# A change to a kernel

A Trainium2 kernel in raw Bass. Each change is traced through the code before it is run; then its result is given, and at the end why.

## The kernel

This version passes the check below.

~~~python
from contextlib import ExitStack
import concourse.bass as bass
import concourse.mybir as mybir
import numpy as np
F32 = mybir.dt.float32
F32R = mybir.dt.float32r
I32 = mybir.dt.int32
ALU = mybir.AluOpType
ACT = mybir.ActivationFunctionType
F, D, P = 32, 64, 128
BATCH, BLK = 2048, 512
NBLK = BATCH // BLK
TB = BLK // P
DUO = 2 * D
NPAIR = F * (F - 1) // 2
NM = F // 2
GROUPS = list(range(F - 2, -1, -1))
DUOS = [(i, m) for i in GROUPS for m in sorted(range((i + 1) // 2, NM), reverse=i == 0)]
NDUO = len(DUOS)
NUNIT = NDUO // 2
NQUAD = NDUO // 4
QCH = 16
NCH = NQUAD // QCH
NGRP = len(GROUPS)
FIRST = {i: next(d for d, (g, _) in enumerate(DUOS) if g == i) for i in GROUPS}
LAST = {i: max(d for d, (g, _) in enumerate(DUOS) if g == i) for i in GROUPS}
LAST_UNIT = {m: max(d for d, (_, k) in enumerate(DUOS) if k == m) // 2 for m in range(NM)}
NROWS = 4
NWRAW = 2
NPROD = 4
NLEFT = 3
NTWICE = 3
LAG = 4
W_AHEAD = 3
W_PART = 4 * QCH
def pair_index(i, j):
    return i * F - i * (i + 1) // 2 + (j - i - 1)
def halves(d):
    i, m = DUOS[d]
    return [pair_index(i, j) if j > i else None for j in (2 * m, 2 * m + 1)]
EMPTY = [d for d in range(NDUO) if halves(d)[0] is None]
def quad_runs(n):
    runs = []
    for c, p in enumerate(h for d in range(4 * n, 4 * n + 4) for h in halves(d)):
        if p is None:
            continue
        if runs and runs[-1][0] + runs[-1][2] == c and runs[-1][1] + runs[-1][2] == p:
            runs[-1][2] += 1
        else:
            runs.append([c, p, 1])
    return [(c * D, p, k) for c, p, k in runs]
def quad_spans(n):
    spans = []
    for c, _, k in quad_runs(n):
        if spans and spans[-1][1] == c:
            spans[-1][1] = c + k * D
        else:
            spans.append([c, c + k * D])
    return spans
def z_row(d):
    return d // (4 * QCH), 32 * (d % 4) + 2 * (d // 4 % QCH)
def twice_slots():
    slots, place = {}, 0
    for i in GROUPS:
        slots[i] = place % NTWICE
        place += 2 if i in (8, 5) else 1
    return slots
SLOT = twice_slots()
def before_in_ring(slots, order, x):
    at = order.index(x)
    for k in range(at - 1, at - 1 - len(order), -1):
        if slots[order[k]] == slots[x]:
            return (0 if k >= 0 else -1), order[k]
def block_steps():
    before = {d: [] for d in range(NDUO)}
    at = 0
    for i in GROUPS[2:]:
        _, user = before_in_ring(SLOT, GROUPS, i)
        free = FIRST[min(i + 2, F - 2)] if user != i + 2 else FIRST[i + 1]
        if i % 2 == 1:
            at_lo = min(at + 4, FIRST[i])
            before[at_lo].append(("lo", i // 2, 0))
            free = max(free, min(at_lo + 4, FIRST[i]))
        at = max(at, free)
        before[at].append(("f", i, 0))
        if i % 2 == 0 and i > 0:
            before[at].append(("x", i // 2 - 1, 0))
    for at, kind, v in ((4, "x", NM - 1), (6, "lo", NM - 1), (8, "f", F - 2), (8, "x", NM - 2),
                        (11, "lo", NM - 2), (13, "f", F - 3)):
        before[FIRST[0] + at].append((kind, v, 1))
    steps = []
    for d in range(NDUO):
        steps += before[d] + [("left", d, 0)]
        n, rest = divmod(d - 3 - LAG, 4)
        if rest == 0:
            steps.append(("sum", n % NQUAD, 0 if n >= 0 else -1))
    return steps
PROLOGUE = [("x", NM - 1, 0), ("lo", NM - 1, 0), ("f", F - 2, 0),
            ("x", NM - 2, 0), ("lo", NM - 2, 0), ("f", F - 3, 0)]
STEPS = block_steps()
def steps_of(first, last):
    steps = [s for s in STEPS if not (first and s[2] < 0) and not (last and s[2] > 0)]
    if last:
        steps += [(kind, v, 0) for kind, v, o in STEPS if o < 0]
    return (PROLOGUE if first else []) + steps
F_COUNT = {i: F - 1 - i for i in GROUPS}
X_COUNT = {m: NM - m for m in range(NM)}
def wait(engine, semaphore, value):
    if not isinstance(value, int) or value > 0:
        engine.wait_ge(semaphore, value)
def over_blocks(engine, body):
    body(0, True, False)
    with engine.Fori(1, NBLK - 1) as b:
        body(b, False, False)
    body(NBLK - 1, False, True)
def build(nc, t):
    H1, H2 = t["W_top2"].shape
    ND = t["dense_ctx"].shape[1]
    K1, K2 = H1 // P, H2 // P
    tables = [t[f"tbl_{f}"] for f in range(F)]
    w_top1 = t["W_top1"]
    z_dram = nc.dram_tensor("z_dram", (NBLK, P, NCH, BLK), F32, kind="Internal").ap()
    w1_dram = nc.dram_tensor("w1_dram", (P, NCH, H1), F32, kind="Internal").ap()
    with ExitStack() as ctx:
        sb = lambda name, shape, dt=F32: ctx.enter_context(nc.sbuf_tensor(name, shape, dt))
        ps = lambda name, shape: ctx.enter_context(nc.psum_tensor(name, shape, F32))
        sem = lambda name: ctx.enter_context(nc.semaphore(name))
        ident = sb("ident", [P, P])
        pick = sb("pick", [P, 64])
        w_raw = sb("w_raw", [P, NWRAW, 4 * DUO])
        xT = sb("xT", [P, NM, BLK])
        x_parts = sb("x_parts", [P, 2, BLK], F32R)
        x_twice = sb("x_twice", [P, NTWICE, 2, BLK], F32R)
        rows = sb("rows", [P, NROWS, TB, 2, D])
        prod = sb("prod", [P, NPROD, 2, BLK])
        z_out = sb("z_out", [P, BLK])
        ids_now = sb("ids_now", [P, TB, F], I32)
        with nc.sbuf_tensor("w_split_a", [P, W_PART, DUO], F32R) as w_a, \
                nc.sbuf_tensor("w_split_b", [P, NDUO - W_PART, DUO], F32R) as w_b:
            pass
        w1 = sb("w1", [P, NCH, H1])
        w2 = sb("w2", [P, K1, H2])
        w1d = sb("w1d", [ND, H1])
        w3 = sb("w3", [P, K2])
        b1 = sb("b1", [P, K1])
        b2 = sb("b2", [P, K2])
        dense = sb("dense", [P, BATCH // P, ND])
        zT = [sb(f"zT{b}", [P, NCH, BLK]) for b in range(NBLK)]
        h1T = sb("h1T", [P, 2, K1, BLK])
        h2T = sb("h2T", [P, 2, K2, BLK])
        denseT = sb("denseT", [ND, BATCH])
        y_sb = sb("y_sb", [1, BATCH])
        N_TOP_IN = 7
        def w_cols(d, a, e):
            part, d = (w_a, d) if d < W_PART else (w_b, d - W_PART)
            return part[:, :, :].rearrange("p d c -> p (d c)")[:, DUO * d + a:DUO * d + e]
        left = ps("left", [P, 2 * NLEFT, BLK])
        z_ps = ps("z_ps", [P, BLK])
        x_ps = ps("x_ps", [P, BLK])
        h1_ps, h2_ps, y_ps, d_ps = left[:, 0:2, :], left[:, 2:4, :], left[0:1, 4, :], x_ps[0:ND, :]
        ids_loaded = sem("ids_loaded")
        const_set = sem("const_set")
        consts = sem("consts")
        w_zeroed = sem("w_zeroed")
        rows_loaded = [sem(f"rows_loaded{r}") for r in range(NROWS)]
        w_loaded = [sem(f"w_loaded{r}") for r in range(NWRAW)]
        w_hi = sem("w_hi")
        w_ready = sem("w_ready")
        pairs_begun = sem("pairs_begun")
        x_in_psum = sem("x_in_psum")
        x_ready = sem("x_ready")
        x_hi = sem("x_hi")
        x_lo = sem("x_lo")
        f_ready = sem("f_ready")
        left_done = sem("left_done")
        prod_ready = sem("prod_ready")
        sum_done = sem("sum_done")
        z_copied = sem("z_copied")
        z_stored = sem("z_stored")
        w1_moved = sem("w1_moved")
        top_in = sem("top_in")
        zT_in = [sem(f"zT_in{b}") for b in range(NBLK)]
        d_in_psum = sem("d_in_psum")
        d_ready = sem("d_ready")
        h1_in_psum = sem("h1_in_psum")
        h1_ready = sem("h1_ready")
        h2_in_psum = sem("h2_in_psum")
        h2_ready = sem("h2_ready")
        y_in_psum = sem("y_in_psum")
        y_ready = sem("y_ready")
        y_out = sem("y_out")
        block = ctx.enter_context(nc.Block())
        @block.sync
        def _(sp):
            def store_z(b, c):
                sp.wait_ge(z_copied, NCH * b + c + 1)
                sp.dma_start(z_dram[b, :, c, :], z_out[:, :]).then_inc(z_stored, 16)
            for n in range(NQUAD):
                if n >= NWRAW:
                    sp.wait_ge(w_ready, n - NWRAW + 1)
                for c, p, k in quad_runs(n):
                    for half in (0, D):
                        sp.dma_start(w_raw[half:half + D, n % NWRAW, c:c + k * D].rearrange("d (p e) -> d p e", e=D),
                                     t["L0_rec_W"][p:p + k, :, :].rearrange("p d e -> d p e")).then_inc(w_loaded[n % NWRAW], 16)
                if n % QCH == 8 and n > QCH:
                    store_z(0, n // QCH - 1)
            store_z(0, NCH - 1)
            sp.wait_ge(w_zeroed, 1)
            zeros = w_cols(EMPTY[0], 0, D)[0:8, :].bitcast(F32)
            for c in range(NCH):
                for d in range(4 * QCH * c, 4 * QCH * (c + 1)):
                    _, r = z_row(d)
                    lower, upper = halves(d)
                    if lower is None:
                        sp.dma_start(w1_dram[r, c, :].rearrange("(a n) -> a n", n=D), zeros).then_inc(w1_moved, 16)
                        sp.dma_start(w1_dram[r + 1:r + 2, c, :], w_top1[upper:upper + 1, :]).then_inc(w1_moved, 16)
                    else:
                        sp.dma_start(w1_dram[r:r + 2, c, :], w_top1[lower:lower + 2, :]).then_inc(w1_moved, 16)
                store_z(1, c)
            with sp.Fori(2, NBLK - 1) as b:
                for c in range(NCH):
                    store_z(b, c)
            store_z(NBLK - 1, 0)
            sp.wait_ge(left_done, NDUO * (NBLK - 1) + W_PART)
            sp.wait_ge(w1_moved, 16 * (NDUO + len(EMPTY)))
            sp.wait_ge(z_stored, 16 * NCH * (NBLK - 1))
            sp.dma_start(w1[:, :, :], w1_dram[:, :, :]).then_inc(top_in, 16)
            sp.dma_start(w2[:, :, :], t["W_top2"].rearrange("(k p) n -> p k n", p=P)).then_inc(top_in, 16)
            sp.dma_start(w1d[:, :], w_top1[NPAIR:NPAIR + ND, :]).then_inc(top_in, 16)
            sp.dma_start(dense[:, :, :], t["dense_ctx"].rearrange("(t p) k -> p t k", p=P)).then_inc(top_in, 16)
            sp.dma_start(b1[:, :], t["b_top1"].rearrange("(k p) -> p k", p=P), allow_slow_non_contiguous=True).then_inc(top_in, 16)
            sp.dma_start(b2[:, :], t["b_top2"].rearrange("(k p) -> p k", p=P), allow_slow_non_contiguous=True).then_inc(top_in, 16)
            sp.dma_start(w3[:, :], t["W_top3"].rearrange("(k p) o -> p (k o)", p=P), allow_slow_non_contiguous=True).then_inc(top_in, 16)
            for b in range(2):
                sp.dma_start(zT[b][:, :, :], z_dram[b, :, :, :]).then_inc(zT_in[b], 16)
            for c in range(1, NCH - 1):
                store_z(NBLK - 1, c)
            sp.wait_ge(left_done, NDUO * NBLK)
            for b in range(2, NBLK - 1):
                sp.dma_start(zT[b][:, :, :], z_dram[b, :, :, :]).then_inc(zT_in[b], 16)
            store_z(NBLK - 1, NCH - 1)
            sp.wait_ge(z_stored, 16 * NCH * NBLK)
            sp.dma_start(zT[NBLK - 1][:, :, :], z_dram[NBLK - 1, :, :, :]).then_inc(zT_in[NBLK - 1], 16)
            sp.wait_ge(y_ready, NBLK)
            sp.dma_start(t["y"].rearrange("b o -> o b"), y_sb[:, :]).then_inc(y_out, 16)
            sp.wait_ge(y_out, 16)
        @block.gpsimd
        def _(pool):
            nc.gpsimd.memset(ident[:, :], 0.0).then_inc(const_set, 1)
            nc.gpsimd.memset(pick[:, :], 0.0).then_inc(const_set, 1)
            pool.wait_ge(const_set, 2)
            nc.gpsimd.affine_select(out=ident[:, :], in_=ident[:, :], compare_op=ALU.not_equal, fill=1.0,
                                    base=0, pattern=[[-1, P]], channel_multiplier=1).then_inc(consts, 1)
            pool.wait_ge(consts, 1)
            nc.gpsimd.memset(pick[0:D, 30:31], 1.0).then_inc(consts, 1)
            pool.wait_ge(consts, 2)
            nc.gpsimd.memset(pick[D:P, 31:32], 1.0).then_inc(consts, 1)
            ids = t["ids"].rearrange("(t p) f -> p t f", p=P)
            def body(b):
                for r in range(NROWS):
                    wait(pool, rows_loaded[r], 16 * 2 * TB * (NM // NROWS) * b)
                pool.dma_start(ids_now[:, :, :], ids[:, bass.ds(b * TB, TB), :]).then_inc(ids_loaded, 16)
                pool.wait_ge(ids_loaded, 16 * b + 16)
                for s in range(NM):
                    m = NM - 1 - s
                    r = s % NROWS
                    wait(pool, x_in_psum, NM * b + s - NROWS + 1)
                    pool.sem_inc(pairs_begun, 1)
                    for f in (2 * m + 1, 2 * m):
                        for k in range(TB):
                            pool.indirect_dma_start(
                                rows[:, r, k, f % 2, :], None, tables[f],
                                bass.IndirectOffsetOnAxis(ap=ids_now[:, k, f:f + 1], axis=0),
                            ).then_inc(rows_loaded[r], 16)
            body(0)
            with pool.Fori(1, NBLK) as b:
                body(b)
        @block.scalar
        def _(act):
            def split_w(n):
                loads = sum(2 * len(quad_runs(k)) for k in range(n % NWRAW, n + 1, NWRAW))
                act.wait_ge(w_loaded[n % NWRAW], 16 * loads)
                for a, e in quad_spans(n):
                    last = nc.scalar.activation(w_cols(4 * n, a, e), w_raw[:, n % NWRAW, a:e], ACT.Copy)
                last.then_inc(w_hi, 1)
            def body(b0, first, final):
                w_next = 0
                for kind, v, o in steps_of(first, final):
                    b = b0 + o
                    if first and kind == "left" and v % 4 == 0:
                        while w_next < min(NQUAD, v // 4 + W_AHEAD):
                            split_w(w_next)
                            w_next += 1
                    if kind == "x":
                        wait(act, x_in_psum, NM * b + X_COUNT[v])
                        wait(act, prod_ready, NUNIT * b - NUNIT + LAST_UNIT[v] + 1)
                        nc.scalar.activation(xT[:, v, :], x_ps[:, :], ACT.Copy).then_inc(x_ready, 1)
                        wait(act, f_ready, NGRP * b + F_COUNT.get(2 * v + 2, 0))
                        nc.scalar.activation(x_parts[:, 0, :], x_ps[:, :], ACT.Copy).then_inc(x_hi, 1)
                    if kind == "f":
                        wait(act, x_lo, NM * b + X_COUNT[v // 2])
                        ob, user = before_in_ring(SLOT, GROUPS, v)
                        wait(act, left_done, NDUO * (b + ob) + LAST[user] + 1)
                        parts = x_parts[D * (v % 2):D * (v % 2) + D, :, :]
                        nc.scalar.activation(x_twice[0:D, SLOT[v], :, :], parts, ACT.Copy)
                        nc.scalar.activation(x_twice[D:P, SLOT[v], :, :], parts, ACT.Copy).then_inc(f_ready, 1)
                    if kind == "sum" and v % QCH == QCH - 1:
                        c = v // QCH
                        wait(act, sum_done, NQUAD * b + v + 1)
                        wait(act, z_stored, 16 * (NCH * b + c))
                        nc.scalar.activation(z_out[:, :], z_ps[:, :], ACT.Copy).then_inc(z_copied, 1)
            over_blocks(act, body)
            for b in range(NBLK):
                act.wait_ge(d_in_psum, b + 1)
                nc.scalar.activation(denseT[:, b * BLK:(b + 1) * BLK], d_ps, ACT.Copy).then_inc(d_ready, 1)
            act.wait_ge(top_in, 16 * N_TOP_IN)
            for b in range(NBLK):
                for q in range(K1):
                    act.wait_ge(h1_in_psum, K1 * b + q + 1)
                    if b >= 2:
                        act.wait_ge(h2_in_psum, K2 * (b - 1))
                    nc.scalar.activation(h1T[:, b % 2, q, :], h1_ps[:, (K1 * b + q) % 2, :], ACT.Relu,
                                         bias=b1[:, q:q + 1]).then_inc(h1_ready, 1)
                for q in range(K2):
                    act.wait_ge(h2_in_psum, K2 * b + q + 1)
                    if b >= 2:
                        act.wait_ge(y_in_psum, b - 1)
                    nc.scalar.activation(h2T[:, b % 2, q, :], h2_ps[:, (K2 * b + q) % 2, :], ACT.Relu,
                                         bias=b2[:, q:q + 1]).then_inc(h2_ready, 1)
                act.wait_ge(y_in_psum, b + 1)
                nc.scalar.activation(y_sb[:, b * BLK:(b + 1) * BLK], y_ps, ACT.Copy).then_inc(y_ready, 1)
        @block.vector
        def _(dve):
            for d in EMPTY:
                last = nc.vector.memset(w_cols(d, 0, D).bitcast(F32), 0.0)
            last.then_inc(w_zeroed, 1)
            def split_w(n):
                dve.wait_ge(w_hi, n + 1)
                for a, e in quad_spans(n):
                    cols = w_cols(4 * n, a, e)[D:P, :]
                    last = nc.vector.tensor_tensor(cols, w_raw[D:P, n % NWRAW, a:e], cols, ALU.subtract)
                last.then_inc(w_ready, 1)
            def body(b0, first, final):
                w_next = 0
                for kind, v, o in steps_of(first, final):
                    b = b0 + o
                    if first and kind == "left" and v % 4 == 0:
                        while w_next < min(NQUAD, v // 4 + W_AHEAD):
                            split_w(w_next)
                            w_next += 1
                    if kind == "lo":
                        wait(dve, x_hi, NM * b + X_COUNT[v])
                        nc.vector.tensor_tensor(x_parts[:, 1, :], x_ps[:, :], x_parts[:, 0, :],
                                                ALU.subtract).then_inc(x_lo, 1)
                    if kind == "left" and v % 2 == 1:
                        u = v // 2
                        m0, m1 = DUOS[v - 1][1], DUOS[v][1]
                        wait(dve, left_done, NDUO * b + v + 1)
                        wait(dve, x_ready, NM * b + X_COUNT[min(m0, m1)])
                        wait(dve, sum_done, NQUAD * b + (u - NPROD) // 2 + 1)
                        if m0 == m1:
                            other = xT[:, m0:m0 + 1, :].to_broadcast([P, 2, BLK])
                        else:
                            step = m1 - m0
                            other = xT[:, m0:m1 + 1:step, :] if step > 0 else xT[:, m0:m1 - 1 if m1 else None:step, :]
                        nc.vector.tensor_tensor(prod[:, u % NPROD, :, :], left[:, 2 * (u % NLEFT):2 * (u % NLEFT) + 2, :],
                                                other, ALU.mult).then_inc(prod_ready, 1)
            over_blocks(dve, body)
        @block.tensor
        def _(pe):
            pe.wait_ge(consts, 3)
            def body(b0, first, final):
                for kind, v, o in steps_of(first, final):
                    b = b0 + o
                    if kind == "x":
                        s = NM - 1 - v
                        wait(pe, rows_loaded[s % NROWS], 16 * 2 * TB * (NM // NROWS * b + s // NROWS + 1))
                        wait(pe, x_ready, NM * b + X_COUNT[v] - 1)
                        wait(pe, x_lo, NM * b + X_COUNT[v] - 1)
                        for k in range(TB):
                            both = rows[:, s % NROWS, k, :, :].rearrange("p f d -> p (f d)")
                            last = nc.tensor.transpose(x_ps[:, k * P:(k + 1) * P], both, ident[:, :])
                        last.then_inc(x_in_psum, 1)
                    if kind == "left":
                        i, u = DUOS[v][0], v // 2
                        if v == FIRST[i]:
                            wait(pe, f_ready, NGRP * b + F_COUNT[i])
                        if first and v % 4 == 0:
                            pe.wait_ge(w_ready, v // 4 + 1)
                        if v % 2 == 0:
                            ob, user = before_in_ring([k % NLEFT for k in range(NUNIT)], list(range(NUNIT)), u)
                            wait(pe, prod_ready, NUNIT * (b + ob) + user + 1)
                        place = 2 * (u % NLEFT) + v % 2
                        for part in range(2):
                            last = nc.tensor.matmul(left[:, place, :], w_cols(v, 0, DUO),
                                                    x_twice[:, SLOT[i], part, :], start=part == 0, stop=part == 1)
                        last.then_inc(left_done, 1)
                    if kind == "sum":
                        wait(pe, prod_ready, NUNIT * b + 2 * v + 2)
                        k = v % QCH
                        if k == 0:
                            wait(pe, z_copied, NCH * b + v // QCH)
                        for q in range(4):
                            last = nc.tensor.matmul(z_ps[32 * q:32 * q + 32, :], pick[:, 30 - 2 * k:62 - 2 * k],
                                                    prod[:, (2 * v + q // 2) % NPROD, q % 2, :],
                                                    start=k == 0, stop=k == QCH - 1)
                        last.then_inc(sum_done, 1)
            over_blocks(pe, body)
            pe.wait_ge(top_in, 16 * N_TOP_IN)
            for b in range(NBLK):
                if b:
                    pe.wait_ge(d_ready, b)
                for k in range(TB):
                    last = nc.tensor.transpose(d_ps[:, k * P:(k + 1) * P], dense[:, TB * b + k, :], ident[:, :])
                last.then_inc(d_in_psum, 1)
            pe.wait_ge(d_ready, NBLK)
            for b in range(NBLK):
                pe.wait_ge(zT_in[b], 16)
                for q in range(K1):
                    n = K1 * b + q
                    if n >= 2:
                        pe.wait_ge(h1_ready, n - 1)
                    for c in range(NCH):
                        nc.tensor.matmul(h1_ps[:, n % 2, :], w1[:, c, q * P:(q + 1) * P], zT[b][:, c, :],
                                         start=c == 0, stop=False)
                    nc.tensor.matmul(h1_ps[:, n % 2, :], w1d[:, q * P:(q + 1) * P], denseT[:, b * BLK:(b + 1) * BLK],
                                     start=False, stop=True).then_inc(h1_in_psum, 1)
                pe.wait_ge(h1_ready, K1 * (b + 1))
                for q in range(K2):
                    n = K2 * b + q
                    if n >= 2:
                        pe.wait_ge(h2_ready, n - 1)
                    for c in range(K1):
                        last = nc.tensor.matmul(h2_ps[:, n % 2, :], w2[:, c, q * P:(q + 1) * P], h1T[:, b % 2, c, :],
                                                start=c == 0, stop=c == K1 - 1)
                    last.then_inc(h2_in_psum, 1)
                pe.wait_ge(h2_ready, K2 * (b + 1))
                if b:
                    pe.wait_ge(y_ready, b)
                for c in range(K2):
                    last = nc.tensor.matmul(y_ps, w3[:, c:c + 1], h2T[:, b % 2, c, :], start=c == 0, stop=c == K2 - 1)
                last.then_inc(y_in_psum, 1)
def kernel(**inputs):
    import concourse.bacc as bacc
    from concourse.bass_utils import run_bass_kernel_spmd
    nc = bacc.Bacc("TRN2", target_bir_lowering=False, num_devices=1)
    arrays, tensors = {}, {}
    for name, value in inputs.items():
        a = np.ascontiguousarray(value)
        arrays[f"in_{name}"] = a
        tensors[name] = nc.dram_tensor(f"in_{name}", a.shape, mybir.dt.from_np(a.dtype), kind="ExternalInput").ap()
    tensors["y"] = nc.dram_tensor("out_y", (BATCH, 1), F32, kind="ExternalOutput").ap()
    build(nc, tensors)
    result = run_bass_kernel_spmd(nc, [arrays], core_ids=[0])
    return result.results[0]["out_y"]
~~~

## The check

Each version is built for the chip and then run in the instruction-level simulator with its race detector on. The run must end, and the outputs must be finite and agree with the reference within bounds. A version can fail by a data race, a semaphore race, a deadlock, NaN or inf, wrong values, a read of memory that it has not written, or a refusal by the build. The simulator fills memory that was never written with NaN and refuses most reads of bytes that still belong to an earlier tile.

## Change 1, to the kernel above

~~~diff
--- before.py
+++ after.py
@@ -32,16 +32,19 @@
 NTWICE = 3
 LAG = 4
 W_AHEAD = 3
-W_PART = 4 * QCH
+W_PART = 3 * 4 * QCH
+W_POOL = (32, 58)
+F_VECTOR = 22
 def pair_index(i, j):
     return i * F - i * (i + 1) // 2 + (j - i - 1)
 def halves(d):
     i, m = DUOS[d]
     return [pair_index(i, j) if j > i else None for j in (2 * m, 2 * m + 1)]
 EMPTY = [d for d in range(NDUO) if halves(d)[0] is None]
-def quad_runs(n):
+def loads(n):
+    order = sorted(range(4 * n, 4 * n + 4), key=lambda d: DUOS[d][1]) if DUOS[4 * n][0] == 0 else range(4 * n, 4 * n + 4)
     runs = []
-    for c, p in enumerate(h for d in range(4 * n, 4 * n + 4) for h in halves(d)):
+    for c, p in enumerate(h for d in order for h in halves(d)):
         if p is None:
             continue
         if runs and runs[-1][0] + runs[-1][2] == c and runs[-1][1] + runs[-1][2] == p:
@@ -49,13 +52,16 @@
         else:
             runs.append([c, p, 1])
     return [(c * D, p, k) for c, p, k in runs]
-def quad_spans(n):
+def pieces(n):
+    if DUOS[4 * n][0] == 0:
+        return [(DUO * k + D * (halves(4 * n + k)[0] is None), DUO * (3 - k) + D * (halves(4 * n + k)[0] is None),
+                 DUO - D * (halves(4 * n + k)[0] is None)) for k in range(4)]
     spans = []
-    for c, _, k in quad_runs(n):
-        if spans and spans[-1][1] == c:
-            spans[-1][1] = c + k * D
+    for c, _, k in loads(n):
+        if spans and spans[-1][0] + spans[-1][2] == c:
+            spans[-1][2] += k * D
         else:
-            spans.append([c, c + k * D])
+            spans.append([c, c, k * D])
     return spans
 def z_row(d):
     return d // (4 * QCH), 32 * (d % 4) + 2 * (d // 4 % QCH)
@@ -103,8 +109,11 @@
     if last:
         steps += [(kind, v, 0) for kind, v, o in STEPS if o < 0]
     return (PROLOGUE if first else []) + steps
+F_UPPER = {m: max(0, min(F - 1 - F_VECTOR, F - 1 - (2 * m + 2))) for m in range(NM)}
 F_COUNT = {i: F - 1 - i for i in GROUPS}
 X_COUNT = {m: NM - m for m in range(NM)}
+X_AT = {v: sum(k == "left" for k, _, _ in STEPS[:at]) for at, (kind, v, o) in enumerate(STEPS) if (kind, o) == ("x", 0)}
+TOP_STEPS = [(1, 0), (1, 1), (2, 0), (1, 2), (2, 1), (3, 0), (1, 3), (2, 2), (3, 1), (2, 3), (3, 2), (3, 3)]
 def wait(engine, semaphore, value):
     if not isinstance(value, int) or value > 0:
         engine.wait_ge(semaphore, value)
@@ -121,6 +130,8 @@
     w_top1 = t["W_top1"]
     z_dram = nc.dram_tensor("z_dram", (NBLK, P, NCH, BLK), F32, kind="Internal").ap()
     w1_dram = nc.dram_tensor("w1_dram", (P, NCH, H1), F32, kind="Internal").ap()
+    dense_dram = nc.dram_tensor("dense_dram", (ND, NBLK, BLK), F32, kind="Internal").ap()
+    assert ND == len(EMPTY)
     with ExitStack() as ctx:
         sb = lambda name, shape, dt=F32: ctx.enter_context(nc.sbuf_tensor(name, shape, dt))
         ps = lambda name, shape: ctx.enter_context(nc.psum_tensor(name, shape, F32))
@@ -140,24 +151,25 @@
             pass
         w1 = sb("w1", [P, NCH, H1])
         w2 = sb("w2", [P, K1, H2])
-        w1d = sb("w1d", [ND, H1])
         w3 = sb("w3", [P, K2])
         b1 = sb("b1", [P, K1])
         b2 = sb("b2", [P, K2])
-        dense = sb("dense", [P, BATCH // P, ND])
-        zT = [sb(f"zT{b}", [P, NCH, BLK]) for b in range(NBLK)]
+        zT = sb("zT", [P, NBLK, NCH, BLK])
         h1T = sb("h1T", [P, 2, K1, BLK])
         h2T = sb("h2T", [P, 2, K2, BLK])
-        denseT = sb("denseT", [ND, BATCH])
         y_sb = sb("y_sb", [1, BATCH])
-        N_TOP_IN = 7
+        N_TOP_IN = 5
         def w_cols(d, a, e):
             part, d = (w_a, d) if d < W_PART else (w_b, d - W_PART)
             return part[:, :, :].rearrange("p d c -> p (d c)")[:, DUO * d + a:DUO * d + e]
         left = ps("left", [P, 2 * NLEFT, BLK])
         z_ps = ps("z_ps", [P, BLK])
         x_ps = ps("x_ps", [P, BLK])
-        h1_ps, h2_ps, y_ps, d_ps = left[:, 0:2, :], left[:, 2:4, :], left[0:1, 4, :], x_ps[0:ND, :]
+        h1_ps, h2_ps, y_ps = left[:, 0:2, :], left[:, 2:4, :], left[0:1, 4, :]
+        dense = z_out[:, 0:BATCH // P * ND].rearrange("p (t k) -> p t k", k=ND)
+        dense_ps = left[0:ND, 0:NBLK, :]
+        denseT = prod[0:ND, 2:4, :, :].rearrange("k a b n -> k (a b) n")
+        first_ids_loaded = sem("first_ids_loaded")
         ids_loaded = sem("ids_loaded")
         const_set = sem("const_set")
         consts = sem("consts")
@@ -180,8 +192,12 @@
         w1_moved = sem("w1_moved")
         top_in = sem("top_in")
         zT_in = [sem(f"zT_in{b}") for b in range(NBLK)]
-        d_in_psum = sem("d_in_psum")
-        d_ready = sem("d_ready")
+        dense_in = sem("dense_in")
+        dense_in_psum = sem("dense_in_psum")
+        denseT_ready = sem("denseT_ready")
+        dense_stored = sem("dense_stored")
+        dense_rows_in = [sem("dense_rows_in"), sem("last_dense_rows_in")]
+        f_upper = sem("f_upper")
         h1_in_psum = sem("h1_in_psum")
         h1_ready = sem("h1_ready")
         h2_in_psum = sem("h2_in_psum")
@@ -195,24 +211,28 @@
             def store_z(b, c):
                 sp.wait_ge(z_copied, NCH * b + c + 1)
                 sp.dma_start(z_dram[b, :, c, :], z_out[:, :]).then_inc(z_stored, 16)
+            sp.dma_start(ids_now[:, :, :], t["ids"].rearrange("(t p) f -> p t f", p=P)[:, 0:TB, :]).then_inc(first_ids_loaded, 16)
+            sp.dma_start(dense[:, :, :], t["dense_ctx"].rearrange("(t p) k -> p t k", p=P)).then_inc(dense_in, 16)
             for n in range(NQUAD):
+                if n == NWRAW:
+                    sp.wait_ge(denseT_ready, 1)
+                    sp.dma_start(dense_dram[:, :, :], denseT).then_inc(dense_stored, 16)
                 if n >= NWRAW:
                     sp.wait_ge(w_ready, n - NWRAW + 1)
-                for c, p, k in quad_runs(n):
+                for c, p, k in loads(n):
                     for half in (0, D):
                         sp.dma_start(w_raw[half:half + D, n % NWRAW, c:c + k * D].rearrange("d (p e) -> d p e", e=D),
                                      t["L0_rec_W"][p:p + k, :, :].rearrange("p d e -> d p e")).then_inc(w_loaded[n % NWRAW], 16)
                 if n % QCH == 8 and n > QCH:
                     store_z(0, n // QCH - 1)
             store_z(0, NCH - 1)
-            sp.wait_ge(w_zeroed, 1)
-            zeros = w_cols(EMPTY[0], 0, D)[0:8, :].bitcast(F32)
             for c in range(NCH):
                 for d in range(4 * QCH * c, 4 * QCH * (c + 1)):
                     _, r = z_row(d)
                     lower, upper = halves(d)
                     if lower is None:
-                        sp.dma_start(w1_dram[r, c, :].rearrange("(a n) -> a n", n=D), zeros).then_inc(w1_moved, 16)
+                        k = NPAIR + EMPTY.index(d)
+                        sp.dma_start(w1_dram[r:r + 1, c, :], w_top1[k:k + 1, :]).then_inc(w1_moved, 16)
                         sp.dma_start(w1_dram[r + 1:r + 2, c, :], w_top1[upper:upper + 1, :]).then_inc(w1_moved, 16)
                     else:
                         sp.dma_start(w1_dram[r:r + 2, c, :], w_top1[lower:lower + 2, :]).then_inc(w1_moved, 16)
@@ -220,27 +240,31 @@
             with sp.Fori(2, NBLK - 1) as b:
                 for c in range(NCH):
                     store_z(b, c)
-            store_z(NBLK - 1, 0)
+            for c in range(NCH - 1):
+                store_z(NBLK - 1, c)
             sp.wait_ge(left_done, NDUO * (NBLK - 1) + W_PART)
             sp.wait_ge(w1_moved, 16 * (NDUO + len(EMPTY)))
             sp.wait_ge(z_stored, 16 * NCH * (NBLK - 1))
+            sp.wait_ge(dense_stored, 16)
             sp.dma_start(w1[:, :, :], w1_dram[:, :, :]).then_inc(top_in, 16)
+            for b in range(NBLK - 1):
+                sp.dma_start(zT[:, b, :, :], z_dram[b, :, :, :]).then_inc(zT_in[b], 16)
             sp.dma_start(w2[:, :, :], t["W_top2"].rearrange("(k p) n -> p k n", p=P)).then_inc(top_in, 16)
-            sp.dma_start(w1d[:, :], w_top1[NPAIR:NPAIR + ND, :]).then_inc(top_in, 16)
-            sp.dma_start(dense[:, :, :], t["dense_ctx"].rearrange("(t p) k -> p t k", p=P)).then_inc(top_in, 16)
             sp.dma_start(b1[:, :], t["b_top1"].rearrange("(k p) -> p k", p=P), allow_slow_non_contiguous=True).then_inc(top_in, 16)
             sp.dma_start(b2[:, :], t["b_top2"].rearrange("(k p) -> p k", p=P), allow_slow_non_contiguous=True).then_inc(top_in, 16)
             sp.dma_start(w3[:, :], t["W_top3"].rearrange("(k p) o -> p (k o)", p=P), allow_slow_non_contiguous=True).then_inc(top_in, 16)
-            for b in range(2):
-                sp.dma_start(zT[b][:, :, :], z_dram[b, :, :, :]).then_inc(zT_in[b], 16)
-            for c in range(1, NCH - 1):
-                store_z(NBLK - 1, c)
-            sp.wait_ge(left_done, NDUO * NBLK)
-            for b in range(2, NBLK - 1):
-                sp.dma_start(zT[b][:, :, :], z_dram[b, :, :, :]).then_inc(zT_in[b], 16)
+            def dense_rows(b, e):
+                for k, d in enumerate(EMPTY):
+                    c, r = z_row(d)
+                    sp.dma_start(zT[r:r + 1, b:e, c, :], dense_dram[k:k + 1, b:e, :]).then_inc(dense_rows_in[b // (NBLK - 1)], 16)
+            for b in range(NBLK - 1):
+                sp.wait_ge(zT_in[b], 16)
+            dense_rows(0, NBLK - 1)
             store_z(NBLK - 1, NCH - 1)
             sp.wait_ge(z_stored, 16 * NCH * NBLK)
-            sp.dma_start(zT[NBLK - 1][:, :, :], z_dram[NBLK - 1, :, :, :]).then_inc(zT_in[NBLK - 1], 16)
+            sp.dma_start(zT[:, NBLK - 1, :, :], z_dram[NBLK - 1, :, :, :]).then_inc(zT_in[NBLK - 1], 16)
+            sp.wait_ge(zT_in[NBLK - 1], 16)
+            dense_rows(NBLK - 1, NBLK)
             sp.wait_ge(y_ready, NBLK)
             sp.dma_start(t["y"].rearrange("b o -> o b"), y_sb[:, :]).then_inc(y_out, 16)
             sp.wait_ge(y_out, 16)
@@ -256,14 +280,35 @@
             pool.wait_ge(consts, 2)
             nc.gpsimd.memset(pick[D:P, 31:32], 1.0).then_inc(consts, 1)
             ids = t["ids"].rearrange("(t p) f -> p t f", p=P)
-            def body(b):
-                for r in range(NROWS):
-                    wait(pool, rows_loaded[r], 16 * 2 * TB * (NM // NROWS) * b)
-                pool.dma_start(ids_now[:, :, :], ids[:, bass.ds(b * TB, TB), :]).then_inc(ids_loaded, 16)
-                pool.wait_ge(ids_loaded, 16 * b + 16)
+            def split_w(n):
+                pool.wait_ge(w_ready, n)
+                pool.wait_ge(w_hi, n + 1)
+                for to, at, k in pieces(n):
+                    cols = w_cols(4 * n, to, to + k)[D:P, :]
+                    last = nc.gpsimd.tensor_tensor(cols, w_raw[D:P, n % NWRAW, at:at + k], cols, ALU.subtract)
+                last.then_inc(w_ready, 1)
+            def body(b, first):
+                w_next = W_POOL[0]
+                if not first:
+                    for r in range(NROWS):
+                        pool.wait_ge(rows_loaded[r], 16 * 2 * TB * (NM // NROWS) * b)
+                    pool.dma_start(ids_now[:, :, :], ids[:, bass.ds(b * TB, TB), :]).then_inc(ids_loaded, 16)
+                    pool.wait_ge(ids_loaded, 16 * b)
+                else:
+                    pool.wait_ge(first_ids_loaded, 16)
                 for s in range(NM):
                     m = NM - 1 - s
                     r = s % NROWS
+                    if first and s >= NROWS:
+                        w_end = min(W_POOL[1], (X_AT.get(m + NROWS, 0) - 1) // 4 + W_AHEAD)
+                        if w_next < w_end:
+                            for k in range(1, NROWS + 1):
+                                pool.wait_ge(rows_loaded[(s - k) % NROWS], 16 * 2 * TB * ((s - k) // NROWS + 1))
+                        while w_next < w_end:
+                            split_w(w_next)
+                            w_next += 1
+                        if w_next > W_POOL[0]:
+                            pool.wait_ge(w_ready, w_next)
                     wait(pool, x_in_psum, NM * b + s - NROWS + 1)
                     pool.sem_inc(pairs_begun, 1)
                     for f in (2 * m + 1, 2 * m):
@@ -272,16 +317,21 @@
                                 rows[:, r, k, f % 2, :], None, tables[f],
                                 bass.IndirectOffsetOnAxis(ap=ids_now[:, k, f:f + 1], axis=0),
                             ).then_inc(rows_loaded[r], 16)
-            body(0)
+                for r in range(NROWS if first else 0):
+                    pool.wait_ge(rows_loaded[r], 16 * 2 * TB * NM // NROWS)
+                while first and w_next < W_POOL[1]:
+                    split_w(w_next)
+                    w_next += 1
+            body(0, True)
             with pool.Fori(1, NBLK) as b:
-                body(b)
+                body(b, False)
         @block.scalar
         def _(act):
             def split_w(n):
-                loads = sum(2 * len(quad_runs(k)) for k in range(n % NWRAW, n + 1, NWRAW))
-                act.wait_ge(w_loaded[n % NWRAW], 16 * loads)
-                for a, e in quad_spans(n):
-                    last = nc.scalar.activation(w_cols(4 * n, a, e), w_raw[:, n % NWRAW, a:e], ACT.Copy)
+                count = sum(2 * len(loads(k)) for k in range(n % NWRAW, n + 1, NWRAW))
+                act.wait_ge(w_loaded[n % NWRAW], 16 * count)
+                for to, at, k in pieces(n):
+                    last = nc.scalar.activation(w_cols(4 * n, to, to + k), w_raw[:, n % NWRAW, at:at + k], ACT.Copy)
                 last.then_inc(w_hi, 1)
             def body(b0, first, final):
                 w_next = 0
@@ -296,49 +346,56 @@
                         wait(act, prod_ready, NUNIT * b - NUNIT + LAST_UNIT[v] + 1)
                         nc.scalar.activation(xT[:, v, :], x_ps[:, :], ACT.Copy).then_inc(x_ready, 1)
                         wait(act, f_ready, NGRP * b + F_COUNT.get(2 * v + 2, 0))
+                        wait(act, f_upper, (F - 1 - F_VECTOR) * b + F_UPPER[v])
                         nc.scalar.activation(x_parts[:, 0, :], x_ps[:, :], ACT.Copy).then_inc(x_hi, 1)
                     if kind == "f":
                         wait(act, x_lo, NM * b + X_COUNT[v // 2])
                         ob, user = before_in_ring(SLOT, GROUPS, v)
                         wait(act, left_done, NDUO * (b + ob) + LAST[user] + 1)
                         parts = x_parts[D * (v % 2):D * (v % 2) + D, :, :]
-                        nc.scalar.activation(x_twice[0:D, SLOT[v], :, :], parts, ACT.Copy)
-                        nc.scalar.activation(x_twice[D:P, SLOT[v], :, :], parts, ACT.Copy).then_inc(f_ready, 1)
+                        last = nc.scalar.activation(x_twice[0:D, SLOT[v], :, :], parts, ACT.Copy)
+                        if v < F_VECTOR:
+                            last = nc.scalar.activation(x_twice[D:P, SLOT[v], :, :], parts, ACT.Copy)
+                        last.then_inc(f_ready, 1)
                     if kind == "sum" and v % QCH == QCH - 1:
                         c = v // QCH
                         wait(act, sum_done, NQUAD * b + v + 1)
                         wait(act, z_stored, 16 * (NCH * b + c))
                         nc.scalar.activation(z_out[:, :], z_ps[:, :], ACT.Copy).then_inc(z_copied, 1)
+            act.wait_ge(dense_in_psum, 1)
+            nc.scalar.activation(denseT, dense_ps, ACT.Copy).then_inc(denseT_ready, 1)
             over_blocks(act, body)
-            for b in range(NBLK):
-                act.wait_ge(d_in_psum, b + 1)
-                nc.scalar.activation(denseT[:, b * BLK:(b + 1) * BLK], d_ps, ACT.Copy).then_inc(d_ready, 1)
             act.wait_ge(top_in, 16 * N_TOP_IN)
-            for b in range(NBLK):
-                for q in range(K1):
-                    act.wait_ge(h1_in_psum, K1 * b + q + 1)
-                    if b >= 2:
-                        act.wait_ge(h2_in_psum, K2 * (b - 1))
-                    nc.scalar.activation(h1T[:, b % 2, q, :], h1_ps[:, (K1 * b + q) % 2, :], ACT.Relu,
-                                         bias=b1[:, q:q + 1]).then_inc(h1_ready, 1)
-                for q in range(K2):
-                    act.wait_ge(h2_in_psum, K2 * b + q + 1)
-                    if b >= 2:
-                        act.wait_ge(y_in_psum, b - 1)
-                    nc.scalar.activation(h2T[:, b % 2, q, :], h2_ps[:, (K2 * b + q) % 2, :], ACT.Relu,
-                                         bias=b2[:, q:q + 1]).then_inc(h2_ready, 1)
-                act.wait_ge(y_in_psum, b + 1)
-                nc.scalar.activation(y_sb[:, b * BLK:(b + 1) * BLK], y_ps, ACT.Copy).then_inc(y_ready, 1)
+            for layer, b in TOP_STEPS:
+                if layer == 1:
+                    for q in range(K1):
+                        act.wait_ge(h1_in_psum, K1 * b + q + 1)
+                        if b >= 2:
+                            act.wait_ge(h2_in_psum, K2 * (b - 1))
+                        nc.scalar.activation(h1T[:, b % 2, q, :], h1_ps[:, (K1 * b + q) % 2, :], ACT.Relu,
+                                             bias=b1[:, q:q + 1]).then_inc(h1_ready, 1)
+                if layer == 2:
+                    for q in range(K2):
+                        act.wait_ge(h2_in_psum, K2 * b + q + 1)
+                        if b >= 2:
+                            act.wait_ge(y_in_psum, b - 1)
+                        nc.scalar.activation(h2T[:, b % 2, q, :], h2_ps[:, (K2 * b + q) % 2, :], ACT.Relu,
+                                             bias=b2[:, q:q + 1]).then_inc(h2_ready, 1)
+                if layer == 3:
+                    act.wait_ge(y_in_psum, b + 1)
+                    nc.scalar.activation(y_sb[:, b * BLK:(b + 1) * BLK], y_ps, ACT.Copy).then_inc(y_ready, 1)
         @block.vector
         def _(dve):
             for d in EMPTY:
                 last = nc.vector.memset(w_cols(d, 0, D).bitcast(F32), 0.0)
             last.then_inc(w_zeroed, 1)
             def split_w(n):
+                if n == W_POOL[1]:
+                    dve.wait_ge(w_ready, n)
                 dve.wait_ge(w_hi, n + 1)
-                for a, e in quad_spans(n):
-                    cols = w_cols(4 * n, a, e)[D:P, :]
-                    last = nc.vector.tensor_tensor(cols, w_raw[D:P, n % NWRAW, a:e], cols, ALU.subtract)
+                for to, at, k in pieces(n):
+                    cols = w_cols(4 * n, to, to + k)[D:P, :]
+                    last = nc.vector.tensor_tensor(cols, w_raw[D:P, n % NWRAW, at:at + k], cols, ALU.subtract)
                 last.then_inc(w_ready, 1)
             def body(b0, first, final):
                 w_next = 0
@@ -346,10 +403,19 @@
                     b = b0 + o
                     if first and kind == "left" and v % 4 == 0:
                         while w_next < min(NQUAD, v // 4 + W_AHEAD):
-                            split_w(w_next)
+                            if not W_POOL[0] <= w_next < W_POOL[1]:
+                                split_w(w_next)
                             w_next += 1
+                    if kind == "f" and v >= F_VECTOR:
+                        wait(dve, x_hi, NM * b + X_COUNT[v // 2])
+                        wait(dve, x_lo, NM * b + X_COUNT[v // 2])
+                        ob, user = before_in_ring(SLOT, GROUPS, v)
+                        wait(dve, left_done, NDUO * (b + ob) + LAST[user] + 1)
+                        nc.vector.tensor_copy(x_twice[D:P, SLOT[v], :, :],
+                                              x_parts[D * (v % 2):D * (v % 2) + D, :, :]).then_inc(f_upper, 1)
                     if kind == "lo":
                         wait(dve, x_hi, NM * b + X_COUNT[v])
+                        wait(dve, f_upper, (F - 1 - F_VECTOR) * b + F_UPPER[v])
                         nc.vector.tensor_tensor(x_parts[:, 1, :], x_ps[:, :], x_parts[:, 0, :],
                                                 ALU.subtract).then_inc(x_lo, 1)
                     if kind == "left" and v % 2 == 1:
@@ -357,6 +423,8 @@
                         m0, m1 = DUOS[v - 1][1], DUOS[v][1]
                         wait(dve, left_done, NDUO * b + v + 1)
                         wait(dve, x_ready, NM * b + X_COUNT[min(m0, m1)])
+                        if first and u == 2:
+                            dve.wait_ge(dense_stored, 16)
                         wait(dve, sum_done, NQUAD * b + (u - NPROD) // 2 + 1)
                         if m0 == m1:
                             other = xT[:, m0:m0 + 1, :].to_broadcast([P, 2, BLK])
@@ -385,6 +453,8 @@
                         i, u = DUOS[v][0], v // 2
                         if v == FIRST[i]:
                             wait(pe, f_ready, NGRP * b + F_COUNT[i])
+                            if i >= F_VECTOR:
+                                wait(pe, f_upper, (F - 1 - F_VECTOR) * b + F_COUNT[i])
                         if first and v % 4 == 0:
                             pe.wait_ge(w_ready, v // 4 + 1)
                         if v % 2 == 0:
@@ -405,41 +475,41 @@
                                                     prod[:, (2 * v + q // 2) % NPROD, q % 2, :],
                                                     start=k == 0, stop=k == QCH - 1)
                         last.then_inc(sum_done, 1)
+            pe.wait_ge(dense_in, 16)
+            for k in range(BATCH // P):
+                last = nc.tensor.transpose(dense_ps[:, k // TB, k % TB * P:(k % TB + 1) * P], dense[:, k, :], ident[:, :])
+            last.then_inc(dense_in_psum, 1)
+            pe.wait_ge(denseT_ready, 1)
             over_blocks(pe, body)
             pe.wait_ge(top_in, 16 * N_TOP_IN)
-            for b in range(NBLK):
-                if b:
-                    pe.wait_ge(d_ready, b)
-                for k in range(TB):
-                    last = nc.tensor.transpose(d_ps[:, k * P:(k + 1) * P], dense[:, TB * b + k, :], ident[:, :])
-                last.then_inc(d_in_psum, 1)
-            pe.wait_ge(d_ready, NBLK)
-            for b in range(NBLK):
-                pe.wait_ge(zT_in[b], 16)
-                for q in range(K1):
-                    n = K1 * b + q
-                    if n >= 2:
-                        pe.wait_ge(h1_ready, n - 1)
-                    for c in range(NCH):
-                        nc.tensor.matmul(h1_ps[:, n % 2, :], w1[:, c, q * P:(q + 1) * P], zT[b][:, c, :],
-                                         start=c == 0, stop=False)
-                    nc.tensor.matmul(h1_ps[:, n % 2, :], w1d[:, q * P:(q + 1) * P], denseT[:, b * BLK:(b + 1) * BLK],
-                                     start=False, stop=True).then_inc(h1_in_psum, 1)
-                pe.wait_ge(h1_ready, K1 * (b + 1))
-                for q in range(K2):
-                    n = K2 * b + q
-                    if n >= 2:
-                        pe.wait_ge(h2_ready, n - 1)
-                    for c in range(K1):
-                        last = nc.tensor.matmul(h2_ps[:, n % 2, :], w2[:, c, q * P:(q + 1) * P], h1T[:, b % 2, c, :],
-                                                start=c == 0, stop=c == K1 - 1)
-                    last.then_inc(h2_in_psum, 1)
-                pe.wait_ge(h2_ready, K2 * (b + 1))
-                if b:
-                    pe.wait_ge(y_ready, b)
-                for c in range(K2):
-                    last = nc.tensor.matmul(y_ps, w3[:, c:c + 1], h2T[:, b % 2, c, :], start=c == 0, stop=c == K2 - 1)
-                last.then_inc(y_in_psum, 1)
+            for layer, b in TOP_STEPS:
+                if layer == 1:
+                    pe.wait_ge(dense_rows_in[b // (NBLK - 1)], 16 * ND)
+                    for q in range(K1):
+                        n = K1 * b + q
+                        if n >= 2:
+                            pe.wait_ge(h1_ready, n - 1)
+                        for c in range(NCH):
+                            last = nc.tensor.matmul(h1_ps[:, n % 2, :], w1[:, c, q * P:(q + 1) * P], zT[:, b, c, :],
+                                                    start=c == 0, stop=c == NCH - 1)
+                        last.then_inc(h1_in_psum, 1)
+                if layer == 2:
+                    pe.wait_ge(h1_ready, K1 * (b + 1))
+                    for q in range(K2):
+                        n = K2 * b + q
+                        if n >= 2:
+                            pe.wait_ge(h2_ready, n - 1)
+                        for c in range(K1):
+                            last = nc.tensor.matmul(h2_ps[:, n % 2, :], w2[:, c, q * P:(q + 1) * P], h1T[:, b % 2, c, :],
+                                                    start=c == 0, stop=c == K1 - 1)
+                        last.then_inc(h2_in_psum, 1)
+                if layer == 3:
+                    pe.wait_ge(h2_ready, K2 * (b + 1))
+                    if b:
+                        pe.wait_ge(y_ready, b)
+                    for c in range(K2):
+                        last = nc.tensor.matmul(y_ps, w3[:, c:c + 1], h2T[:, b % 2, c, :], start=c == 0, stop=c == K2 - 1)
+                    last.then_inc(y_in_psum, 1)
 def kernel(**inputs):
     import concourse.bacc as bacc
     from concourse.bass_utils import run_bass_kernel_spmd
~~~

### Trace

1. Hunks in order.
- Constants: `W_PART` 64 to 192, `W_POOL`, `F_VECTOR`; `loads`/`pieces` replace `quad_runs`/`quad_spans`, with a sorted order for group 0.
- `F_UPPER`, `X_AT`, `TOP_STEPS`; `dense_dram`; `assert ND == len(EMPTY)`.
- SBUF: `w1d`, `dense`, `denseT` tensors go, `zT` becomes one tensor. `dense` aliases `z_out`, `denseT` aliases `prod` slots 2 and 3, `dense_ps` aliases `left` banks 0 to 3. New semaphores.
- Sync: first ids, dense load and store, `w1_dram` rows, tail loads, `dense_rows`; the wait on `w_zeroed` is removed.
- Pool: `split_w` for quads 32 to 57.
- Scalar and vector: upper `x_twice` copy moves to vector for groups 22 to 30 (`f_upper`).
- Tensor: dense transposes first, top layers by `TOP_STEPS`.

2. Sizes. NDUO = 256, NQUAD = 64, NCH = 4. EMPTY holds the duos with 2m = i: 16 of them, for i = 30, 28, ..., 0. Duo 0 is (30, 15), so EMPTY[0] = 0. The value of ND is not printed.

3. Aliasing of `w_a`. It holds 192·128·4 = 98304 bytes per partition, and the top tensors reuse that space. `zeros` of shape [8, 64] gave H1 = 512, so `w1` is 8192 and `zT` 4·4·512·4 = 32768. `h1T` is 16384. With H2 up to 512, `w2` is at most 8192, `h2T` at most 16384, `y_sb` 8192, total near 90 KiB, inside `w_a`. The loads follow `sp.wait_ge(left_done, NDUO * (NBLK - 1) + W_PART)` = 960, after the last read of `w_a`. That order holds.

4. The removed `sp.wait_ge(w_zeroed, 1)`. The vector memsets write `w_cols(d, 0, D)` for EMPTY duos; the tensor engine reads them in `left`. Vector increments `w_ready` for n = 0 on a later instruction, and tensor waits `w_ready >= 1` before duo 0. Later waits on `prod_ready` and `x_lo` also follow the memsets in the vector queue, which the Trainium skill, "PSUM — Partial Sum Buffer", calls strict FIFO. `pieces` skips those columns, so scalar does not write them. The removed wait guarded only the `zeros` DMA, which is gone.

5. Group 0 order. Its duos are m = 15 down to 0, d = 240 to 255, quads 60 to 63. For n = 60, sorted order is m = 12..15, pairs 23 to 30, one run of 8. `pieces` k = 0 is duo 240 (m = 15), `at` = 128·3, the fourth sorted place. For n = 63, k = 3 is m = 0, empty: `to` = 448, `at` = 64, length 64, and `loads` starts at column 64. The mapping agrees.

6. Dense aliases. `dense` in `z_out`: DMA, `dense_in`, transposes, and the first scalar write of `z_out` comes after `act.wait_ge(dense_in_psum, 1)`. `dense_ps`: tensor waits `denseT_ready` before `left`. `denseT`: the first write of `prod` slot 2 is u = 2, behind `dve.wait_ge(dense_stored, 16)`; slot 3 at u = 3 follows in the same queue. The store is issued at n = 2 after `denseT_ready`, which needs only `dense_in` and `consts`. No cycle there.

7. `w_ready` with two incrementers. Vector gives 1 to 32, pool quad n waits `w_ready >= n` and gives n + 1 up to 58, vector at n = 58 waits 58. Each increment is ordered after the previous one, so the count stays a sequence.

8. Can pool's placement deadlock? `X_AT` of pair i/2 − 1 is the duo count before step ("f", i). FIRST values: 30:0, 29:1, 28:2, 27:4, 26:6, 25:9, 24:12, 23:16, 22:20, 21:25, 20:30, 19:36, 18:42, 17:49, 16:56, 15:64, 14:72, 13:81, 12:90, 11:100, 10:110, 9:121, 8:132, 7:144, 6:156, 5:169, 4:182, 3:196, 2:210, 1:225, 0:240. Pool at step s waits for the transpose of pair m + 4. At s = 15, m = 0, that is pair 4, placed with f(10) at FIRST[12] = 90. `w_end` = 89 // 4 + 3 = 25 < 32, so no split happens in the loop; earlier s give smaller values. All 26 splits run after the block 0 gathers. Split n needs `w_hi >= n + 1`; scalar issues it at left v with v // 4 + 3 > n, needing `w_loaded`, which needs `w_ready >= n − 1`. Scalar's other waits before that point concern earlier duos and quads below n. Block 1 pairs are needed from duo 244 on, after quad 57. `store_z(0, 1)` at n = 40 needs sum 31, near duo 131 (quad 32, 33), already loaded. No cycle is found.

9. Pool operands. `cols` is float32r and `w_raw` float32, both in SBUF on partitions 64 to 127, with no PSUM operand. Whether GpSimd may write float32r, the Trainium skill does not say. Within a quad the pieces are disjoint. Consecutive pool instructions use the same partitions per core, and the increment sits on the last piece. `ids_loaded` now waits 16·b: 16 at b = 1, 48 at b = 3, matching one load per later block.

10. `f_upper` counts. Groups 30 to 22 give 9 per block, F_COUNT 1 to 9. F_UPPER[14] = 1, F_UPPER[10] = 9, F_UPPER[9] = min(9, 11) = 9, F_UPPER[15] = 0, so x(15) of block b waits 9b. Step ("f", 30, o = 1) raises 9b + 1 in the previous block's tail, and the final block omits it. Scalar's `x_parts` write waits for the vector reads of group 2v + 2; vector's `lo` waits the same count. The vector copy waits `x_hi`, `x_lo` and `left_done`; the scalar one waits `x_lo` and `left_done`. For even v it reads partitions 0 to 63 and writes 64 to 127, a 64-partition shift new to this engine; the held-instruction model in the Trainium skill, "VectorE: DVE Perf Modes", allows differing start quadrants.

11. Does vector's `lo` race scalar's reads of `x_parts[:, 1]`? `x_hi` follows scalar's `f_ready` wait, which orders it.

12. Tail DMAs. `z_stored >= 16·4·3` = 192 is waited after `store_z(3, 0..2)` are issued, so the count may stand at 224 to 240. Each `store_z` follows `z_copied`, and scalar's copy waits `z_stored >= 16·(4b + c)`, so stores complete one at a time and 192 means the first 12. Scalar itself waits for exactly 192 before copy (3, 0), so the order is also given through `z_copied`. `dense_rows(0, 3)` follows the three `zT_in` waits, writes 16 distinct rows, and reaches 16·ND = 256 on index 0; b = 3 uses index 1. The overwritten rows are the lower halves of empty duos, matched by rows NPAIR + k in `w1_dram`. `top_in` counts w1, w2, b1, b2, w3: 5.

13. `TOP_STEPS`. Both engines walk one list. (1, 2) writes `h1T` slot 0 after `h2_in_psum >= K2`, given at (2, 0). (2, 2) waits `y_in_psum >= 1`, given at (3, 0). (2, 3) waits 2, given at (3, 1). Increments stay in block order per layer. The first top matmul into `left` bank 0 follows the final sums, which waited `prod_ready` to the last unit. The h1, h2 and y banks are distinct.

14. Weighing. No certain fault appears. The riskiest new access is pool's float32r subtraction on `w_cols`, ordered by `pool.wait_ge(w_ready, n)` and `pool.wait_ge(w_hi, n + 1)`; next is `prod` slot 2, closed by `dve.wait_ge(dense_stored, 16)`. The version is forecast to pass.

Verdict before the run: it passes the check (chance of passing: 62 in 100).

### Result

The version failed with a data race.

~~~text
RaceCondition: Serialization hazard (Pool instruction with Q7 core 0 reading SBUF partitions 64-79 then Pool instruction with Q7 core 4 reading SBUF partitions 64-79): the earlier instruction is Pool instruction #166 and engine Pool is only synchronized with Pool instructions through #165 when the current instruction issues; two Q7 cores both reading, or both writing, the same 16 SBUF partitions at the same time can corrupt data and hang the Pool engine (seen on trn2 hardware). Make the Pool engine wait for the earlier instruction's completion before it issues the current one.
Earlier instruction:
I-1150 :  PL TensorTensor wait:S[w_hi]>=58 out=[dt.float32r@w_split_b_set+528896:[[8192, 64], [1, 512]]] in=[dt.float32@w_raw_set+66048:[[1024, 64], [1, 512]], dt.float32r@w_split_b_set+528896:[[8192, 64], [1, 512]]] op=AluOpType.subtract  update:S[w_ready]++1
Current instruction:
I-1178 :  PL DMACopy out=[dt.float32@rows_set+64:[[2048, 128], [1, 64]]] in=[dt.float32@in_tbl_31_set:[[64, 1000], [1, 64]], dt.int32@ids_now_set+31:[[128, 128], [1, 1]], R[Pool_last_index_1176]] queue=qPoolDynamic mode=Copy oob_is_err=True cce_op=AluOpType.bypass single_packet=False ant_dge_precooked=False  update:S[rows_loaded0]+=16
~~~

## Trying a fix

The message pairs `Pool` instruction #166, a subtraction that waits `w_hi` >= 58, hence `split_w(57)`, with a gather from `tbl_31` into `rows_loaded0`: the first of block 1. The subtraction starts at partition 64, so Q7 core 0 reads 64-79; the gather covers 128 partitions, so core 4 reads them. `split_w(57)` waits `w_ready` >= 57, which covers #165. The added loop `while first and w_next < W_POOL[1]:` ends with no wait for its own 58th count. The next waits, `rows_loaded` and `ids_loaded`, concern DMAs, and the `x_in_psum` wait ahead of the gather counts a transpose of block 0; none of them covers this subtraction. `Pool` must wait `w_ready` >= 58 before block 1. One wait after that loop supplies it once, ahead of the ids load as well; inside `Fori` it would repeat. The in-loop splits already have `pool.wait_ge(w_ready, w_next)`, and `rows_loaded` waits precede both split loops.

~~~diff
--- before.py
+++ after.py
@@ -323,4 +323,6 @@
                     split_w(w_next)
                     w_next += 1
+                if first:
+                    pool.wait_ge(w_ready, w_next)
             body(0, True)
             with pool.Fori(1, NBLK) as b:
~~~

After the loop `w_next` is 58, so the wait covers the last subtraction before any block 1 Pool work. Its count needs only `Pool`'s own issued instruction, so no cycle arises. Vector's increment to 59 follows its own wait for 58, hence follows every counted increment, and is no semaphore race. Memory use stays the same. The remaining risk is a fault in the later blocks or the rewritten tail, which the stopped run may not have reached. Chance of passing: 83 in 100.

The patched version passed the check.

The pass confirms that the missing Pool wait was the only fault the check found; the patched version was not run on a chip. The wait cures the fault by ordering the last subtraction before block 1. It gives up the overlap of that subtraction with the load of block 1's `ids_now`. A wait after that load, ahead of the first gather, is another place, though in `Fori` it would repeat.

## Why change 1 failed

The rule comes from the message: two Q7 cores must not both read, or both write, the same 16 partitions at once, whichever tensors are involved. The Trainium skill, "GPSIMD Engine Reference", says that consecutive Pool instructions are no barrier between cores. Before the change no Pool compute ran between gathers; the unawaited memset of `pick[D:P, 31:32]` before the first gathers has no SBUF input. A chip was not run.

The trace in hindsight. Step 9 closed the question with "Consecutive pool instructions use the same partitions per core". That compared splits with splits only. The instructions after the last split are DMAs issued from Pool, and no step set the last subtraction of `body(0, True)` against the first gather of the `Fori`. Step 14 then named only the waits before each split, none after the last.

The printed code showed the gap. The in-loop path has `if w_next > W_POOL[0]: pool.wait_ge(w_ready, w_next)` ahead of the gathers, while the trailing `while` has nothing after it; the patched version adds that wait. Step 8 had found that the trailing loop does the splits.

Step 8's count holds: `X_AT.get(m + NROWS, 0)` is pair 4 at s = 15, "pair i/2 − 1" is placed with f(i), and f(10) lands exactly at FIRST[12] = 90, because the running maximum `at` stands at 81 after f(11).

To carry over. When a change adds Pool compute instructions, work out which Q7 core serves which partitions in each one, counted from the operand's start partition, and compare that with the Pool instructions before and after it, indirect DMAs included. Where two different cores could both read, or both write, the same 16 partitions, check that Pool waits for the earlier instruction's completion before it issues the later one, including across the boundary from a peeled first block into the loop.
